# A change to a kernel

A Trainium2 kernel in raw Bass. Each change is traced through the code before it is run; then its result is given, and at the end why.

## The inputs

The reference program's inputs, by name, type and shape:

~~~text
x: float32 [4, 256, 256]
ctx_512: float32 [4, 64, 64]
g_xattn: float32 [4]
g_ffn: float32 [4]
L0_xattn_Wq: float32 [2048, 256]
L0_xattn_w_kc_q: float32 [16, 128, 192]
L0_xattn_w_kc_kv: float32 [16, 128, 64]
L0_xattn_W_qr: float32 [16, 192, 64]
L0_xattn_W_kr: float32 [16, 64, 64]
L0_xattn_Wo: float32 [256, 2048]
L0_ffn_gate_w: float32 [16, 256]
L0_ffn_gate_b: float32 [16]
L0_ffn_w1: float32 [16, 176, 256]
L0_ffn_b1: float32 [16, 176]
L0_ffn_w2: float32 [16, 256, 176]
L0_ffn_b2: float32 [16, 256]
L0_ffn_w3: float32 [16, 176, 256]
L0_ffn_b3: float32 [16, 176]
L0_ffn_ws1: float32 [352, 256]
L0_ffn_bs1: float32 [352]
L0_ffn_ws2: float32 [256, 352]
L0_ffn_bs2: float32 [256]
L0_ffn_ws3: float32 [352, 256]
L0_ffn_bs3: float32 [352]
L1_xattn_Wq: float32 [2048, 256]
L1_xattn_w_kc_q: float32 [16, 128, 192]
L1_xattn_w_kc_kv: float32 [16, 128, 64]
L1_xattn_W_qr: float32 [16, 192, 64]
L1_xattn_W_kr: float32 [16, 64, 64]
L1_xattn_Wo: float32 [256, 2048]
L1_ffn_w1: float32 [1024, 256]
L1_ffn_b1: float32 [1024]
L1_ffn_w2: float32 [256, 1024]
L1_ffn_b2: float32 [256]
L2_xattn_Wq: float32 [256, 256]
L2_xattn_Wkv_expand: float32 [512, 64]
L2_xattn_Wout: float32 [256, 256]
L2_ffn_weight: float32 [256, 256]
L2_ffn_bias: float32 [256]
L3_xattn_Wq: float32 [256, 256]
L3_xattn_Wkv_expand: float32 [512, 64]
L3_xattn_Wout: float32 [256, 256]
L3_ffn_gate_w: float32 [256, 8]
L3_ffn_w_gate_up: float32 [8, 256, 1024]
L3_ffn_w_down: float32 [8, 512, 256]
L3_ffn_shared_gate_up: float32 [256, 1024]
L3_ffn_shared_down: float32 [512, 256]
~~~

## The kernel

This version passes the check below. Parts that the changes do not touch are left out, as marked.

~~~python
from contextlib import ExitStack
import numpy as np
import concourse.bass as bass
from concourse import mybir
P = 128
F32 = mybir.dt.float32
F32R = mybir.dt.float32r
BF16 = mybir.dt.bfloat16
I32 = mybir.dt.int32
ALU = mybir.AluOpType
ACT = mybir.ActivationFunctionType
AX = mybir.AxisListType.X
B, S, D = 4, 256, 256
L, DC = 64, 64
T = B * S // P
TB = S // P
KD = D // P
H = 16
NP = H // 2
# ... lines 20 to 31 left out
ROT, CQ, R, K = 96, 192, 64, 128
# ... lines 33 to 49 left out
        self.sem, self.n, self.grow = sem, 0, None
# ... lines 51 to 54 left out
    def wait(self, eng, n=None):
# ... lines 56 to 67 left out
def program(nc, A, out, DR):
    with ExitStack() as top:
        phase = [""]
        def sbuf(ctx, name, shape, dt=F32):
            return ctx.enter_context(nc.sbuf_tensor(phase[0] + name, shape, dt))
        def kept(ctx, name, shape, dt=F32):
# ... lines 74 to 76 left out
        def psum(ctx, name, shape, dt=F32):
            return ctx.enter_context(nc.psum_tensor(phase[0] + name, shape, dt))
        used = []
        def sem(ctx, name):
            used.append(nc.alloc_semaphore(phase[0] + name))
            return used[-1]
# ... lines 83 to 86 left out
        X = sbuf(top, "X", [P, T, D])
        XN = sbuf(top, "XN", [P, T, D])
        IDENT = sbuf(top, "IDENT", [P, P])
# ... lines 90 to 92 left out
        GATE = sbuf(top, "GATE", [P, 8])
# ... lines 94 to 208 left out
        def latent_rope(Y, AT):
            with ExitStack() as ctx:
# ... lines 211 to 220 left out
                SM = sbuf(ctx, "SM", [P, 4, H])
                DIFF = XN[:, 0:4, :].rearrange("p t d -> p (t d)")
                PROB = XN[:, 4:8, :].rearrange("p t d -> p (t d)")
                def wide(ap):
                    return ap.rearrange("p (n l) -> p n l", l=L)
                QB = psum(ctx, "QB", [P, 4, 512])
                ST = psum(ctx, "ST", [P, 2, HALF])
                TR = psum(ctx, "TR", [P, 2, 512])
# ... lines 229 to 242 left out
                smax = sem(ctx, "row_max")
                shifted = sem(ctx, "shifted")
                expd = sem(ctx, "exponentials")
                ssum = sem(ctx, "row_sums")
                normed = sem(ctx, "probabilities")
# ... lines 248 to 266 left out
                with nc.Block() as block:
# ... lines 268 to 284 left out
                        def add(p, g):
                            pool.wait_ge(rope_mul, MULS * p + 2 * (g + 1))
                            for q in range(2):
                                pool.tensor_tensor(RP[:, q, g, :], RP[:, q, g, :], RS[:, g, 1 - q, :], ALU.add).then_inc(rope_add, 1)
# ... lines 289 to 313 left out
                    def _(act):
# ... lines 315 to 326 left out
                        def key_value_weights(p):
                            for k in range(2):
                                src, dst = gy_slot(k, p, 0)
                                act.wait_ge(gy_ps, 2 * p + k + 1)
                                act.activation(dst, src, ACT.Copy).then_inc(gy_hi, 1)
                        def keys(p, t):
                            act.wait_ge(keys_ps, 3 * p + t + 1)
                            act.activation(U[:, t, :, :].rearrange("p b l -> p (b l)"), TR[:, t % 2, :], ACT.Copy).then_inc(keys_out, 1)
# ... lines 335 to 376 left out
                    def _(dve):
# ... lines 378 to 383 left out
                        def key_value_weights(p):
                            for k in range(2):
                                src, high = gy_slot(k, p, 0)
                                src, low = gy_slot(k, p, 1)
                                dve.wait_ge(gy_hi, 2 * p + k + 1)
                                dve.tensor_tensor(low, src, high.bitcast(F32), ALU.subtract).then_inc(gy_lo, 1)
                        def mul(p, g, fresh=False):
                            def by_place(ap):
                                return ap.rearrange("p q (b s) -> p q b s", b=2)
                            src = by_place(QB[:, 2 * g:2 * g + 2, :])
# ... lines 394 to 417 left out
                        def sums(p):
                            dve.wait_ge(expd, p + 1)
                            dve.tensor_reduce(SM[:, 1, :], wide(DIFF), AX, ALU.add).then_inc(ssum, 1)
                            dve.wait_ge(ssum, 2 * p + 1)
                            dve.reciprocal(SM[:, 2, :], SM[:, 1, :]).then_inc(ssum, 1)
# ... lines 423 to 445 left out
                    def _(pe):
# ... lines 447 to 469 left out
                        def key_value_weights(p, age):
                            pe.wait_ge(w_lo[1], p + 1)
                            pe.wait_ge(w_lo[2], p + 1)
                            if age > 1:
                                pe.wait_ge(shifted, p - 1)
                            if age > 2:
                                pe.wait_ge(at_lo, p - 2)
                            mm3(pe, TR[:, 0, 0:2 * CQ], both(lambda i: w(O_KR, P, i)), both(lambda i: w(O_QR, 2 * CQ, i))).then_inc(gy_ps, 1)
# ... lines 478 to 480 left out
                        def keys(p, t):
                            if t == 0:
                                pe.wait_ge(gy_lo, 2 * p + 2)
                            if t == 2:
                                pe.wait_ge(keys_out, 3 * p + 1)
                            mm3(pe, TR[:, t % 2, :], both(lambda i: G[i][:, P * t:P * (t + 1)]), both(lambda i: KVB[i][:, :, :].rearrange("p b l -> p (b l)"))).then_inc(keys_ps, 1)
# ... lines 487 to 512 left out
                        def turn(p, last=False):
                            pe.wait_ge(normed, p + 1)
                            if not last:
                                pe.wait_ge(shifted, p + 2)
                            else:
                                pe.wait_ge(at_lo, p)
                            for t in range(T):
                                turn = pe.transpose(TR[:, t // 4, (t % 4) * P:(t % 4 + 1) * P], PROB[:, t * P:(t + 1) * P], IDENT[:, :])
                            turn.then_inc(turned, 1)
# ... lines 522 to 542 left out
                        pe.wait_ge(at_lo, NP - 2)
# ... lines 544 to 546 left out
        def latent_out(Y, AT, gate):
            with ExitStack() as ctx:
                Z = split(ctx, "Z", [P, 2, NP * D])
                ZP = psum(ctx, "ZP", [P, 4, 512])
                OP = psum(ctx, "OP", [P, 2, 512])
                z_ps, z_hi, z_lo = sem(ctx, "z_in_psum"), sem(ctx, "z_hi"), sem(ctx, "z_lo")
                out_ps, added, stats = sem(ctx, "out_in_psum"), sem(ctx, "added"), sem(ctx, "measured")
                ROUNDS = NP // 2
                with nc.Block() as block:
                    @block.tensor
                    def _(pe):
                        def values(b):
                            for r in range(ROUNDS):
# ... lines 560 to 562 left out
                                for q in range(2):
                                    pair = 2 * r + q
                                    last = mm3(pe, ZP[:, n % 4, q * D:(q + 1) * D], (KVB[0][:, b, :], KVB[1][:, b, :]),
                                               (Y[0][:, pair * D:(pair + 1) * D], Y[1][:, pair * D:(pair + 1) * D]))
                                last.then_inc(z_ps, 1)
                        values(0)
                        for b in range(B):
# ... lines 570 to 572 left out
                            for t in range(TB * b, TB * (b + 1)):
                                if t >= 2:
                                    pe.wait_ge(added, t - 1)
                                for pair in range(NP):
                                    at = slice(pair * B * S + t * P, pair * B * S + (t + 1) * P)
                                    last = mm3(pe, OP[:, t % 2, 0:D], (AT[0][:, at], AT[1][:, at]),
                                               (Z[0][:, b % 2, pair * D:(pair + 1) * D], Z[1][:, b % 2, pair * D:(pair + 1) * D]), first=pair == 0, last=pair == NP - 1)
                                last.then_inc(out_ps, 1)
                    @block.scalar
                    def _(act):
                        for n in range(B * ROUNDS):
                            b, r = divmod(n, ROUNDS)
                            act.wait_ge(z_ps, n + 1)
                            if b >= 2:
                                act.wait_ge(out_ps, TB * (b - 1))
                            act.activation(Z[0][:, b % 2, 2 * r * D:2 * (r + 1) * D], ZP[:, n % 4, :], ACT.Copy).then_inc(z_hi, 1)
                    @block.vector
                    def _(dve):
# ... lines 591 to 597 left out
                        for b in range(B):
                            if b + 1 < B:
                                low(b + 1)
                            for t in range(TB * b, TB * (b + 1)):
                                dve.wait_ge(out_ps, t + 1)
                                dve.scalar_tensor_tensor(out=X[:, t, :], in0=OP[:, t % 2, 0:D], scalar=GATE[:, gate:gate + 1], in1=X[:, t, :],
                                                         op0=ALU.mult, op1=ALU.add).then_inc(added, 1)
                                dve.wait_ge(added, t + 1)
                                measure(dve, stats, t)
        def latent_chain(GS, Y, W, SUM, stage_in, scatter, scattered):
            with ExitStack() as ctx:
# ... lines 609 to 614 left out
                GB = psum(ctx, "GB", [P, 4, 512])
                nrm = norm(ctx, "a1", [GB[:, j, :] for j in range(4)])
                W2 = (W, WB)
                ROUNDS = NP // 2
# ... lines 619 to 627 left out
                whole, added, measured, stats = (sem(ctx, s) for s in ("sums_whole", "sums_added", "measured", "stats"))
# ... lines 629 to 634 left out
                with nc.Block() as block:
                    @block.sync
                    def _(sp):
                        for g in range(ROUNDS):
                            for c, rows, cols in SECTIONS if g > 0 else ():
                                if g >= 2:
                                    sp.wait_ge((kr_ps, bt_ps, y_ps)[c], g - 1)
                                sp.dma_start(W2[g % 2][0:rows, :, cols], A["L1_pairs"][2 * g:2 * g + 2, 0:rows, cols].rearrange("a p n -> p a n")).then_inc(w_in[c][g % 2], 16)
                        for i in range(2):
                            sp.wait_ge(sums_done[i], 16 * ((TILES0 + 1 - i) // 2))
                        for half in range(2):
                            tiles = slice(T // 2 * half, T // 2 * (half + 1))
                            for dst, src in ((SUM, "sum_a"), (XN, "sum_b")):
                                sp.dma_start(dst[:, tiles, :], DR[src].rearrange("(t p) d -> p t d", p=P)[:, tiles, :]).then_inc(taken[half], 16)
# ... lines 649 to 658 left out
                    def _(act):
                        for g in range(ROUNDS):
# ... lines 661 to 663 left out
                            act.activation(KR[:, :, :].rearrange("p a n -> p (a n)"), PB[:, 1, :], ACT.Copy).then_inc(kr_sb, 1)
                            act.wait_ge(y_ps, g + 1)
                            act.activation(y_part(g, 0), PB[:, 3, :], ACT.Copy).then_inc(y_hi, 1)
                            for h in range(4):
                                act.wait_ge(g_ps, 4 * g + h + 1)
                                act.activation(g_part(g, h, 0), g_bank(h), ACT.Copy).then_inc(g_hi, 1)
# ... lines 670 to 673 left out
                    def _(dve):
# ... lines 675 to 689 left out
                        for t in range(T):
                            dve.wait_ge(whole, t + 1)
                            dve.tensor_tensor(X[:, t, :], X[:, t, :], XN[:, t, :], ALU.add).then_inc(added, 1)
                            dve.wait_ge(added, t + 1)
# ... lines 694 to 697 left out
                    def _(pe):
                        def step(g):
                            def w(a, c, n, rows=P):
                                return W2[g % 2][0:rows, a, c:c + n]
# ... lines 702 to 751 left out
        def attend(tag, GS, values, gate, scale, causal, ahead=()):
            with ExitStack() as ctx:
                Z = split(ctx, "Z", [P, 2, NP * D])
                DIFF = XN[:, :, :].rearrange("p t d -> p (t d)").rearrange("p (a n) -> p a n", a=2)
                PROB = sbuf(ctx, "PROB", [P, 2, H * L])
                AT = split(ctx, "ATT", [P, 2, NP * P])
                SM = sbuf(ctx, "SM", [P, 2, 3, H])
                SC = psum(ctx, "SC", [P, 2, 512])
                TR = psum(ctx, "TR", [P, 2, 512])
                ZP = psum(ctx, "ZP", [P, 2, 512])
                OP = psum(ctx, "OP", [P, 2, 512])
                scored = sem(ctx, f"{tag}_scored")
                smax, shifted, expd, ssum, normed = (sem(ctx, f"{tag}_{s}") for s in ("row_max", "shifted", "exponentials", "row_sums", "probabilities"))
                turned, at_hi, at_lo = (sem(ctx, f"{tag}_{s}") for s in ("turned", "at_hi", "at_lo"))
                z_ps, z_hi, z_lo = (sem(ctx, f"{tag}_{s}") for s in ("z_in_psum", "z_hi", "z_lo"))
                out_ps, added = sem(ctx, f"{tag}_out_in_psum"), sem(ctx, f"{tag}_added")
                stats = sem(ctx, f"{tag}_stats")
                fetched = sem(ctx, f"{tag}_fetched")
                ROUNDS = NP // 2
                def masks(t):
                    return causal and t % TB == 0
                def wide(ap):
                    return ap.rearrange("p (h l) -> p h l", l=L)
                def flat(bank):
                    return bank[:, :, :].rearrange("p a n -> p (a n)")
                with nc.Block() as block:
# ... lines 778 to 782 left out
                    def _(pe):
                        def score(t):
                            b = t // TB
                            if t >= 1:
                                pe.wait_ge(shifted, t)
                            for j in range(2):
                                if masks(t):
                                    pe.matmul(SC[:, j, :].rearrange("p (h l) -> p h l", l=L), IDENTB[:, :], MASK[:, :].unsqueeze(1).broadcast_to((P, 8, L)), start=True, stop=False)
# ... lines 791 to 802 left out
                        def turn(t):
                            pe.wait_ge(normed, t + 1)
                            if t >= 1:
                                pe.wait_ge(at_lo, t)
                            for pair in range(NP):
                                last = pe.transpose(TR[:, pair // 4, (pair % 4) * P:(pair % 4 + 1) * P], PROB[:, t % 2, pair * P:(pair + 1) * P], IDENT[:, :])
                            last.then_inc(turned, 1)
                        def mix(t):
                            pe.wait_ge(at_lo, t + 1)
                            pe.wait_ge(z_lo, ROUNDS * (t // TB + 1))
                            if t >= 2:
                                pe.wait_ge(added, t - 1)
                            for pair in range(NP):
                                last = mm3(pe, OP[:, t % 2, 0:D], (AT[0][:, t % 2, pair * P:(pair + 1) * P], AT[1][:, t % 2, pair * P:(pair + 1) * P]),
                                           (Z[0][:, t // TB % 2, pair * D:(pair + 1) * D], Z[1][:, t // TB % 2, pair * D:(pair + 1) * D]), first=pair == 0, last=pair == NP - 1)
                            last.then_inc(out_ps, 1)
                        for i in range(T + 2):
# ... lines 820 to 822 left out
                            if 1 <= i <= T:
                                turn(i - 1)
# ... lines 825 to 829 left out
                    def _(act):
                        def z_high(n):
                            b, r = divmod(n, ROUNDS)
                            act.wait_ge(z_ps, n + 1)
                            if b >= 2:
                                act.wait_ge(out_ps, TB * (b - 1))
                            act.activation(Z[0][:, b % 2, 2 * r * D:2 * (r + 1) * D], ZP[:, n % 2, :], ACT.Copy).then_inc(z_hi, 1)
                        for i in range(T + 1):
                            if i < T:
                                z_high(2 * i)
                                act.wait_ge(shifted, i + 1)
                                act.activation(DIFF[:, i % 2, :], DIFF[:, i % 2, :], ACT.Exp, scale=scale).then_inc(expd, 1)
                            if i >= 1:
                                act.wait_ge(turned, i)
                                if i >= 3:
                                    act.wait_ge(out_ps, i - 2)
                                act.activation(AT[0][:, (i - 1) % 2, :], flat(TR), ACT.Copy).then_inc(at_hi, 1)
# ... lines 847 to 849 left out
                    def _(pool):
                        for t in range(T):
                            pool.wait_ge(ssum, 2 * t + 2)
                            if t >= 2:
                                pool.wait_ge(turned, t - 1)
                            pool.tensor_tensor(wide(PROB[:, t % 2, :]), wide(DIFF[:, t % 2, :]), SM[:, t % 2, 2, :].unsqueeze(2).broadcast_to((P, H, L)), ALU.mult).then_inc(normed, 1)
                    @block.vector
                    def _(dve):
# ... lines 858 to 862 left out
                        def shift(t):
                            dve.wait_ge(scored, t + 1)
                            src = wide(flat(SC))
                            if t >= 2:
                                dve.wait_ge(normed, t - 1)
                            dve.tensor_reduce(SM[:, t % 2, 0, :], src, AX, ALU.max).then_inc(smax, 1)
                            dve.wait_ge(smax, t + 1)
                            dve.tensor_tensor(wide(DIFF[:, t % 2, :]), src, SM[:, t % 2, 0, :].unsqueeze(2).broadcast_to((P, H, L)), ALU.subtract).then_inc(shifted, 1)
                        def sums(t):
                            dve.wait_ge(expd, t + 1)
                            dve.tensor_reduce(SM[:, t % 2, 1, :], wide(DIFF[:, t % 2, :]), AX, ALU.add).then_inc(ssum, 1)
                            dve.wait_ge(ssum, 2 * t + 1)
                            dve.reciprocal(SM[:, t % 2, 2, :], SM[:, t % 2, 1, :]).then_inc(ssum, 1)
                        def add(t):
                            dve.wait_ge(out_ps, t + 1)
                            dve.scalar_tensor_tensor(out=X[:, t, :], in0=OP[:, t % 2, 0:D], scalar=GATE[:, gate:gate + 1], in1=X[:, t, :],
                                                     op0=ALU.mult, op1=ALU.add).then_inc(added, 1)
                            dve.wait_ge(added, t + 1)
                            measure(dve, stats, t)
                        for i in range(T + 2):
                            if i >= 3:
                                add(i - 3)
                            if i < T:
                                shift(i)
                                z_low(2 * i)
                                sums(i)
                            if 1 <= i <= T:
                                at = (i - 1) % 2
                                dve.wait_ge(at_hi, i)
                                dve.tensor_tensor(AT[1][:, at, :], flat(TR), AT[0][:, at, :].bitcast(F32), ALU.subtract).then_inc(at_lo, 1)
                            if i < T:
# ... lines 894 to 911 stand in the diff
                OP = psum(ctx, "OP", [P, 512])
                nrm = norm(ctx, tag, [SC[:, j, :] for j in range(4)])
                w_hi, w_lo = sem(ctx, f"{tag}_w_hi"), sem(ctx, f"{tag}_w_lo")
                kv_ps, k_hi, k_lo, v_out = (sem(ctx, f"{tag}_{s}") for s in ("kv_in_psum", "k_hi", "k_lo", "v_out"))
                v_clear = sem(ctx, f"{tag}_v_clear")
# ... lines 917 to 929 stand in the diff
                    return SC[:, 2 * (t % 2):2 * (t % 2) + 2, :].rearrange("p a n -> p (a n)")
                def spread(dst, src):
                    return (dst.rearrange("p (h l) -> p h l", h=8), src.bitcast(F32).unsqueeze(1).broadcast_to((P, 8, L)),
                            MASKH[:, :].unsqueeze(2).broadcast_to((P, 8, L)), ALU.mult)
                def keys_at(b, j):
                    return slice(j * B * L + b * L, j * B * L + (b + 1) * L)
                with nc.Block() as block:
                    @block.tensor
                    def _(pe):
                        pe.wait_ge(w_lo, 1)
                        latent = [part[:, 0:2 * B * L].rearrange("p (b a l) -> p b a l", b=B, a=2)[:, :, 0, :] for part in CWS]
                        for j in range(2):
                            c = 2 * B * L + j * P
                            last = mm3(pe, TR[:, 0, j * B * L:(j + 1) * B * L].rearrange("p (b l) -> p b l", b=B), (CWS[0][:, c:c + P], CWS[1][:, c:c + P]), latent)
                        last.then_inc(kv_ps, 1)
                        for b in range(B):
                            twice = [part[:, 2 * b * L:2 * (b + 1) * L] for part in CWS]
                            c = 2 * B * L + D
                            last = mm3(pe, VBANK[b // 2][:, (b % 2) * D:(b % 2 + 1) * D], twice, (CWS[0][:, c:c + D], CWS[1][:, c:c + D]))
# ... lines 949 to 959 left out
                            for k in range(KD):
                                last = mm3(pe, QBANK[u], (WQ[0][:, k, j * P:(j + 1) * P], WQ[1][:, k, j * P:(j + 1) * P]),
                                           (xt[0][:, k, half * HALF:(half + 1) * HALF], xt[1][:, k, half * HALF:(half + 1) * HALF]), first=k == 0, last=k == KD - 1)
                            last.then_inc(q_ps, 1)
                        def score(t):
                            b, masked = t // TB, t % TB == 0
                            pe.wait_ge(q_lo, 2 * (t // 4 + 1))
                            pe.wait_ge(kb_hi, 2 * (b + 1))
                            pe.wait_ge(kb_lo, 2 * (b + 1))
                            if t >= 2:
                                pe.wait_ge(shifted, t - 1)
                            for j in range(2):
                                dst = SC[:, 2 * (t % 2) + j, :]
                                if masked:
                                    pe.matmul(dst.rearrange("p (h l) -> p h l", l=L), IDENTB[:, :], MASK[:, :].unsqueeze(1).broadcast_to((P, 8, L)), start=True, stop=False)
                                last = mm3(pe, dst, (QT[0][:, j, t * P:(t + 1) * P], QT[1][:, j, t * P:(t + 1) * P]),
# ... lines 976 to 1014 stand in the diff
                        act.activation(CWS[0][:, :], CW[:, :], ACT.Copy).then_inc(w_hi, 1)
# ... lines 1016 to 1029 stand in the diff
                            half, j = divmod(u, 2)
# ... lines 1031 to 1048 stand in the diff
                    @block.gpsimd
# ... lines 1050 to 1065 stand in the diff
                        dve.wait_ge(k_hi, 1)
                        dve.tensor_tensor(KL[:, :], TR[:, 0, :], KH[:, :].bitcast(F32), ALU.subtract).then_inc(k_lo, 1)
                        dve.wait_ge(k_lo, 1)
                        def keys(b):
                            for j in range(2):
                                dve.tensor_tensor(*spread(KB[0][:, b, j, :], KH[:, keys_at(b, j)])).then_inc(kb_hi, 1)
                        keys(0)
                        nrm["vector_low"](dve)
                        for u in range(4):
                            half, j = divmod(u, 2)
                            at = slice(half * HALF, (half + 1) * HALF)
                            dve.wait_ge(q_hi, u + 1)
# ... lines 1078 to 1111 stand in the diff
                LE = sbuf(ctx, "LE", [P, 2048])
                WQT = sbuf(ctx, "WQT", [P, 2, 2048], F32R)
                ASUM = sbuf(ctx, "ASUM", [P, 2])
                THR = sbuf(ctx, "THR", [P, 2, 2])
                B1 = sbuf(ctx, "B1", [P, NF])
                B2 = sbuf(ctx, "B2", [P, D])
                B2G = sbuf(ctx, "B2G", [P, D])
                HF = sbuf(ctx, "HF", [P, 2, HALF])
                HS = split(ctx, "HS", [P, NF, B * S])
                UP = psum(ctx, "UP", [P, 4, 512])
                NB = psum(ctx, "NB", [P, 4, 512])
                nrm = norm(ctx, "f1", [NB[:, j, :] for j in range(4)])
                b_in, fetched = sem(ctx, "b_in"), sem(ctx, "fetched")
                quant = Count(sem(ctx, "quantise_steps"))
                sums_ready, mean_ps = sem(ctx, "sums_ready"), sem(ctx, "mean_in_psum")
                wq_ready = sem(ctx, "ternary_ready")
                b2_ready, b2_added = sem(ctx, "b2_ready"), sem(ctx, "b2_added")
                up_done, gelu_done, h_hi, h_lo = (sem(ctx, s) for s in ("up_done", "gelu_done", "h_hi", "h_lo"))
                down_done, added, stats = sem(ctx, "down_done"), sem(ctx, "added"), sem(ctx, "measured")
                CHUNKS = [(half, f) for half in range(2) for f in range(NF)]
                with nc.Block() as block:
# ... lines 1133 to 1138 left out
                    def _(pool):
                        pool.wait_ge(b2_ready, 1)
                        pool.wait_ge(nrm["xn_ready"], T)
                        pool.tensor_tensor(X[:, :, :], X[:, :, :], B2G[:, :].unsqueeze(1).broadcast_to((P, T, D)), ALU.add).then_inc(b2_added, 1)
                    @block.vector
                    def _(dve):
                        for i in range(2):
                            dve.tensor_reduce(ASUM[:, i:i + 1], WT[:, i, :], AX, ALU.add, apply_absolute_value=True).then_inc(sums_ready, 1)
# ... lines 1147 to 1160 left out
                        dve.tensor_scalar(B2G[:, :], B2[:, :], GATE[:, gate:gate + 1], None, ALU.mult).then_inc(b2_ready, 1)
# ... lines 1162 to 1168 left out
                        def add(t):
                            if t == 0:
                                dve.wait_ge(b2_added, 1)
                            dve.wait_ge(down_done, t + 1)
                            dve.scalar_tensor_tensor(out=X[:, t, :], in0=NB[:, t % 4, 0:D], scalar=GATE[:, gate:gate + 1], in1=X[:, t, :],
                                                     op0=ALU.mult, op1=ALU.add).then_inc(added, 1)
                            dve.wait_ge(added, t + 1)
                            measure(dve, stats, t)
# ... lines 1177 to 1191 left out
                    def _(pe):
# ... lines 1193 to 1206 left out
                        for t in range(T):
                            pe.wait_ge(h_lo, NF * (t // 4 + 1))
                            if t >= 4:
                                pe.wait_ge(added, t - 3)
# ... lines 1211 to 1214 left out
        def int8(gate, ahead):
            with ExitStack() as ctx:
# ... lines 1217 to 1236 left out
                OP = psum(ctx, "OP", [P, 4, 512])
# ... lines 1238 to 1243 left out
                out_ps, added = sem(ctx, "out_in_psum"), sem(ctx, "added")
                bias_ready, bias_added = sem(ctx, "bias_ready"), sem(ctx, "bias_added")
                ysteps, stats = sem(ctx, "scaled"), sem(ctx, "measured")
                def rounded(dve, count, dst, tmp, src, inv):
                    count.inc(dve.tensor_scalar(tmp, src, inv, MAGIC, ALU.mult, ALU.add))
# ... lines 1249 to 1251 left out
                    return dve.tensor_scalar(dst, tmp, -128.0, None, ALU.max)
                with nc.Block() as block:
# ... lines 1254 to 1259 left out
                    def _(pool):
                        pool.wait_ge(bias_ready, 1)
                        pool.wait_ge(nrm["xn_ready"], T)
                        pool.tensor_tensor(X[:, :, :], X[:, :, :], BIG[:, :].unsqueeze(1).broadcast_to((P, T, D)), ALU.add).then_inc(bias_added, 1)
                        pool.wait_ge(bias_added, 1)
                        for t in range(T):
                            pool.wait_ge(ysteps, t + 1)
                            pool.tensor_tensor(X[:, t, :], X[:, t, :], YS[:, t % 4, :], ALU.add).then_inc(added, 1)
                    @block.scalar
                    def _(act):
                        nrm["deviation"](act)
                        for h in range(2):
                            act.wait_ge(xt_ps, h + 1)
                            act.activation(XQT[:, :, h * HALF:(h + 1) * HALF], TP[:, h, :].rearrange("p (k n) -> p k n", k=KD), ACT.Copy).then_inc(xt_sb, 1)
                        act.wait_ge(wt_ps, 1)
                        act.activation(WQT[:, :, :].rearrange("p k o -> p (k o)"), WP[:, :], ACT.Copy).then_inc(wt_ready, 1)
                    @block.vector
                    def _(dve):
                        nrm["vector"](dve)
                        for h in range(2):
                            t4 = slice(4 * h, 4 * h + 4)
                            dve.wait_ge(nrm["xn_ready"], 4 * (h + 1))
                            xst.inc(dve.tensor_reduce(XM[:, 0, t4], XN[:, t4, :], AX, ALU.max, apply_absolute_value=True))
# ... lines 1283 to 1285 left out
                            xst.inc(dve.reciprocal(XM[:, 2, t4], XM[:, 1, t4]))
# ... lines 1287 to 1294 left out
                        wst.inc(dve.tensor_reduce(WM[:, 0, :], WF[:, :, :], AX, ALU.max, apply_absolute_value=True))
# ... lines 1296 to 1302 left out
                        dve.tensor_copy(IDENTR[:, :], IDENT[:, :]).then_inc(ws_ready, 1)
# ... lines 1304 to 1306 left out
                        wst.inc(dve.reciprocal(WM[:, 3, :], WM[:, 2, :]))
# ... lines 1308 to 1310 left out
                        dve.tensor_scalar(BIG[:, :], BI[:, :], GATE[:, gate:gate + 1], None, ALU.mult).then_inc(bias_ready, 1)
                        dve.wait_ge(ws_ps, 1)
                        wst.inc(dve.tensor_scalar(WSB[:, :], SP[:, 0:D], GATE[:, gate:gate + 1], None, ALU.mult))
                        wst.wait(dve)
                        for t in range(T):
                            dve.wait_ge(out_ps, t + 1)
                            if t >= 4:
                                dve.wait_ge(added, t - 3)
                            dve.scalar_tensor_tensor(out=YS[:, t % 4, :], in0=OP[:, t % 4, 0:D], scalar=XM[:, 1, t:t + 1], in1=WSB[:, :],
                                                     op0=ALU.mult, op1=ALU.mult).then_inc(ysteps, 1)
                            if t >= 2:
                                dve.wait_ge(added, t - 1)
                                measure(dve, stats, t - 2)
                        for t in (T - 2, T - 1):
                            dve.wait_ge(added, t + 1)
                            measure(dve, stats, t)
                    @block.tensor
                    def _(pe):
# ... lines 1329 to 1347 left out
                        for t in range(T):
# ... lines 1349 to 1351 left out
                            for k in range(KD):
                                last = pe.matmul(OP[:, t % 4, 0:D], XQT[:, k, t * P:(t + 1) * P], WQT[:, k, :], start=k == 0, stop=k == KD - 1)
                            last.then_inc(out_ps, 1)
        def routed(gate):
# ... lines 1356 to 1358 left out
            with ExitStack() as ctx:
# ... lines 1360 to 1376 left out
                SM = sbuf(ctx, "SM", [P, 6, T])
# ... lines 1378 to 1389 left out
                GU = psum(ctx, "GU", [P, 2, 512])
                DN = psum(ctx, "DN", [P, 2, 512])
# ... lines 1392 to 1416 left out
                with nc.Block() as block:
                    @block.sync
                    def _(sp):
# ... lines 1420 to 1428 left out
                        for i in range(NT):
# ... lines 1430 to 1432 left out
                            if i == NB - 1:
                                sp.wait_ge(shared_added, T)
                                sp.dma_start(out.rearrange("(t p) d -> p t d", p=P), X[:, :, :]).then_inc(stored, 16)
                        sp.wait_ge(stored, 16)
                    @block.gpsimd
                    def _(pool):
# ... lines 1439 to 1441 left out
                        for k in range(2):
                            pool.tensor_copy(XE[:, k, :, D:D + 1].bitcast(I32), IDS[:, :].unsqueeze(2)).then_inc(ids_set, 1)
# ... lines 1444 to 1461 left out
                    def _(act):
# ... lines 1463 to 1465 left out
                        for j in (0, 2):
                            act.wait_ge(xt_turned, j + 1)
                            act.activation(XTF[:, 0, half(j)], NBANK[j], ACT.Copy).then_inc(xt_a, 1)
# ... lines 1469 to 1475 left out
                        def h_copy(n):
# ... lines 1477 to 1479 left out
                            act.activation(HT[:, n % 2, :], HP[:, :], ACT.Copy).then_inc(h_out, 1)
                        for n in range(ITEMS):
                            silu(n)
                            h_copy(n)
                            if n == 0:
                                act.activation(XE[:, 1, :, 0:D], XE[:, 0, :, 0:D], ACT.Copy).then_inc(copied, 1)
                    @block.vector
                    def _(dve):
# ... lines 1488 to 1525 left out
                        def weigh():
# ... lines 1527 to 1534 left out
                            dve.tensor_reduce(XE[:, :, :, D + 1:D + 2].rearrange("p k t o -> p k (t o)"), WEIGHTS[:, :, :, :], AX, ALU.add).then_inc(weights_ready, 1)
# ... lines 1536 to 1563 left out
                        def finish(n):
                            dve.wait_ge(down_done, n + 1)
                            src = DN[:, n % 2, 0:D]
# ... lines 1567 to 1661 left out
        def routed_many(gate, STAGE, MARKED, YB, IDX, stage_in):
            E, NT, NB, NY, HID, ROW = E0, TILES0, 12, 23, HID0, ROW0
# ... lines 1664 to 1688 left out
            with ExitStack() as ctx:
# ... lines 1690 to 1695 left out
                GB = sbuf(ctx, "GB", [P, 2, 2 * HID])
# ... lines 1697 to 1710 left out
                SM = sbuf(ctx, "SM", [P, 5, T])
# ... lines 1712 to 1727 left out
                GU = psum(ctx, "GU", [P, 2, 512])
                DN = psum(ctx, "DN", [P, 2, 512])
# ... lines 1730 to 1771 left out
                with nc.Block() as block:
# ... lines 1773 to 1791 left out
                    def _(pool):
# ... lines 1793 to 1824 left out
                        added = 0
# ... lines 1826 to 1836 left out
                    def _(act):
# ... lines 1838 to 1845 left out
                        def silu(n):
# ... lines 1847 to 1853 left out
                            src = GU[:, 0, 0:2 * HID] if kind == "shared" else GB[:, n % 2, 0:HID]
# ... lines 1855 to 1881 left out
                    def _(dve):
# ... lines 1883 to 1897 left out
                        def wide(ap):
                            return ap.unsqueeze(2).broadcast_to((P, T, E))
# ... lines 1900 to 1902 left out
                        def probabilities():
# ... lines 1904 to 1986 left out
                        def full(n):
# ... lines 1988 to 1993 left out
                            src = GU[:, 1, 0:2 * HID] if kind == "shared" else GB[:, n % 2, HID:2 * HID]
# ... lines 1995 to 2148 left out
        with ExitStack() as ctx:
# ... lines 2150 to 2152 left out
            AT = split(ctx, "AT", [P, NP * B * S])
# ... lines 2154 to 2168 left out
        with ExitStack() as mid:
            CW = sbuf(mid, "CW", [DC, 2 * B * L + 2 * D])
            QO = sbuf(mid, "QO", [P, 4, D])
# ... lines 2172 to 2233 left out
def pairs(Wq, w_kc_q, w_kc_kv, W_qr, W_kr, Wo):
    w = np.zeros((NP, P, PAIR_END), np.float32)
    for h in range(H):
# ... lines 2237 to 2239 left out
        rows = slice(R * j, R * (j + 1))
# ... lines 2241 to 2258 left out
def expert_weights(a):
    def up(g, u):
        return np.concatenate([g.T.reshape(KD, P, -1), u.T.reshape(KD, P, -1)], 2).transpose(1, 0, 2).reshape(P, -1)
    def down(w, b, chunks):
        rows = np.zeros((chunks * P, D), np.float32)
# ... lines 2264 to 2313 left out
~~~

## The check

Each version is built for the chip and then run in the instruction-level simulator with its race detector on. The run must end, and the outputs must be finite and agree with the reference within bounds. A version can fail by a data race, a semaphore race, a deadlock, NaN or inf, wrong values, a read of memory that it has not written, or a refusal by the build. The simulator fills memory that was never written with NaN and refuses most reads of bytes that still belong to an earlier tile. The race detector takes semaphore waits and drains, with what follows from them, as order. Queue order serves between TensorE's matmuls and transposes, except in the row-tile case below; on another engine it does not order a compute instruction's write after an earlier compute instruction's read, whatever the distance. It also counts as data races, when nothing orders them, two engines on one PSUM bank and 32-partition quadrant, reads included; two matmuls from different row tiles of one tiling mode into one bank and quadrant; and two Pool instructions in which different Q7 cores both read or both write the same 16 partitions, the cores being counted from each operand's start partition. A wait on an engine's compute instruction covers its earlier compute instructions. Most reads of SBUF or PSUM bytes last written under another tensor's name are refused, padding included.

## Change 1, to the kernel above

~~~diff
--- before.py
+++ after.py
@@ -894,18 +894,20 @@
                                 z_low(2 * i + 1)
                         add(T - 1)
         def plain_attend(tag, gate, CW, QO, MASKH):
+            VW = 34
             with ExitStack() as ctx:
                 CWS = split(ctx, "CWS", [DC, 2 * B * L + 2 * D])
                 WQ = split(ctx, "WQ", [P, 2, D])
                 KH = sbuf(ctx, "KH", [P, 2 * B * L], F32R)
                 KL = sbuf(ctx, "KL", [P, 2 * B * L], F32R)
                 KB = split(ctx, "KB", [P, B, 2, 512])
-                VP = sbuf(ctx, "VP", [P, B, 2, 640])
+                VB = sbuf(ctx, "VB", [P, B, NP, VW])
                 QT = split(ctx, "QT", [P, 2, B * S])
                 E = sbuf(ctx, "E", [P, 4, H * L])
-                AT = sbuf(ctx, "AT", [P, 2, NP, S])
-                CTS = sbuf(ctx, "CTS", [P, 2, 2, S])
-                SM = sbuf(ctx, "SM", [P, 2, 3, H])
+                AT = sbuf(ctx, "AT", [P, 2, NP, P])
+                CN = sbuf(ctx, "CN", [P, 2, D])
+                CTS = sbuf(ctx, "CTS", [P, 2, D])
+                SM = sbuf(ctx, "SM", [P, 2, 2, H])
                 SC = psum(ctx, "SC", [P, 4, 512])
                 TR = psum(ctx, "TR", [P, 2, 512])
                 CT = psum(ctx, "CT", [P, 512])
@@ -917,13 +919,16 @@
                 kb_hi, kb_lo = sem(ctx, f"{tag}_kb_hi"), sem(ctx, f"{tag}_kb_lo")
                 q_ps, q_hi, q_lo = (sem(ctx, f"{tag}_q_{s}") for s in ("in_psum", "hi", "lo"))
                 scored = sem(ctx, f"{tag}_scored")
-                smax, shifted, expd, ssum, normed = (sem(ctx, f"{tag}_{s}") for s in ("row_max", "shifted", "exponentials", "row_sums", "probabilities"))
+                smax, shifted, expd = (sem(ctx, f"{tag}_{s}") for s in ("row_max", "shifted", "exponentials"))
                 turned, at_out = sem(ctx, f"{tag}_turned"), sem(ctx, f"{tag}_at_out")
-                ctx_ps, ct_out = sem(ctx, f"{tag}_context_in_psum"), sem(ctx, f"{tag}_context_out")
+                ctx_ps, inverse, scaled = (sem(ctx, f"{tag}_{s}") for s in ("context_in_psum", "sums_inverted", "context_scaled"))
+                ct_turned, ct_out = sem(ctx, f"{tag}_context_turned"), sem(ctx, f"{tag}_context_out")
                 out_ps, added, stats = (sem(ctx, f"{tag}_{s}") for s in ("out_in_psum", "added", "measured"))
                 QBANK = (TR[:, 0, :], TR[:, 1, :], CT[:, :], OP[:, :])
                 VBANK = (TR[:, 1, :], CT[:, :])
-                STEPS = T + 5
+                CX = CT[:, 0:NP * VW].rearrange("p (q n) -> p q n", q=NP)
+                CONTEXT, SUMS = CX[:, :, 0:32].rearrange("p q (a c) -> p q a c", a=2), CX[:, :, 32:34]
+                STEPS = T + 2
                 def wide(ap):
                     return ap.rearrange("p (h l) -> p h l", l=L)
                 def scores(t):
@@ -976,39 +981,45 @@
                                            (KB[0][:, b, j, :], KB[1][:, b, j, :]), first=not masked)
                             last.then_inc(scored, 1)
                         def turn(t):
-                            pe.wait_ge(normed, t + 1)
+                            pe.wait_ge(expd, t + 1)
                             if t >= 1:
                                 pe.wait_ge(at_out, t)
                             for pair in range(NP):
                                 last = pe.transpose(TR[:, pair // 4, (pair % 4) * P:(pair % 4 + 1) * P], E[:, t % 4, pair * P:(pair + 1) * P], IDENT[:, :])
                             last.then_inc(turned, 1)
-                        def context(b):
-                            pe.wait_ge(at_out, TB * (b + 1))
-                            if b == 0:
+                        def context(t):
+                            pe.wait_ge(at_out, t + 1)
+                            if t == 0:
                                 pe.wait_ge(v_out, 2 * B)
+                                pe.wait_ge(q_lo, 4)
                             else:
-                                pe.wait_ge(ct_out, b)
-                            for j in range(2):
-                                for q in range(4):
-                                    last = pe.matmul(CT[:, j * S:(j + 1) * S], VP[:, b, j, q * P:(q + 1) * P], AT[:, b % 2, 4 * j + q, :], start=q == 0, stop=q == 3)
+                                pe.wait_ge(scaled, t)
+                            for pair in range(NP):
+                                last = pe.matmul(CX[:, pair, :], AT[:, t % 2, pair, :], VB[:, t // TB, pair, :], start=True, stop=True)
                             last.then_inc(ctx_ps, 1)
-                        def project(b):
-                            pe.wait_ge(ct_out, b + 1)
-                            if b >= 1:
-                                pe.wait_ge(added, TB * b)
-                            for t in range(TB * b, TB * (b + 1)):
-                                for j in range(2):
-                                    last = pe.matmul(OP[:, (t % 2) * D:(t % 2 + 1) * D], CTS[:, b % 2, j, (t % 2) * P:(t % 2 + 1) * P], QO[:, 2 + j, :], start=j == 0, stop=j == 1)
+                        def turn_context(t):
+                            pe.wait_ge(scaled, t + 1)
+                            if t >= 1:
+                                pe.wait_ge(added, t)
+                            for j in range(KD):
+                                last = pe.transpose(OP[:, j * P:(j + 1) * P], CN[:, t % 2, j * P:(j + 1) * P], IDENT[:, :])
+                            last.then_inc(ct_turned, 1)
+                        def project(t):
+                            pe.wait_ge(ct_out, t + 1)
+                            for j in range(KD):
+                                last = pe.matmul(OP[:, D:2 * D], CTS[:, t % 2, j * P:(j + 1) * P], QO[:, 2 + j, :], start=j == 0, stop=j == KD - 1)
                             last.then_inc(out_ps, 1)
                         for i in range(STEPS):
                             if i < T:
                                 score(i)
-                            if i >= 4 and i % 2 == 0 and (i - 4) // 2 < B:
-                                context((i - 4) // 2)
-                            if 2 <= i < T + 2:
-                                turn(i - 2)
-                            if i >= 5 and i % 2 == 1 and (i - 5) // 2 < B:
-                                project((i - 5) // 2)
+                            if 2 <= i:
+                                turn_context(i - 2)
+                            if 1 <= i <= T:
+                                turn(i - 1)
+                            if 2 <= i:
+                                project(i - 2)
+                            if 1 <= i <= T:
+                                context(i - 1)
                     @block.scalar
                     def _(act):
                         nrm["deviation"](act)
@@ -1016,14 +1027,14 @@
                         act.activation(WQ[0][:, :, :], QO[:, 0:2, :], ACT.Copy).then_inc(w_hi, 1)
                         act.wait_ge(kv_ps, 1)
                         act.activation(KH[:, :], TR[:, 0, :], ACT.Copy).then_inc(k_hi, 1)
-                        act.wait_ge(v_clear, 1)
+                        act.wait_ge(v_clear, 3)
                         for n in range(2):
                             act.wait_ge(kv_ps, n + 2)
                             for b in (2 * n, 2 * n + 1):
                                 for a in range(2):
                                     rows = slice(64 * a, 64 * a + 64)
-                                    src = VBANK[n][rows, (b % 2) * D:(b % 2 + 1) * D].rearrange("p (j q a c) -> p j q a c", j=2, q=4, a=2)[:, :, :, a, :]
-                                    dst = VP[rows, b, :, :].rearrange("p j (q r) -> p j q r", q=4)[:, :, :, a * 16:(a + 1) * 16]
+                                    src = VBANK[n][rows, (b % 2) * D:(b % 2 + 1) * D].rearrange("p (q a c) -> p q a c", q=NP, a=2)[:, :, a, :]
+                                    dst = VB[rows, b, :, a * 16:(a + 1) * 16]
                                     act.activation(dst, src, ACT.Copy).then_inc(v_out, 1)
                         nrm["scalar"](act)
                         for u in range(4):
@@ -1031,18 +1042,18 @@
                             act.wait_ge(q_ps, u + 1)
                             act.activation(QT[0][:, j, half * HALF:(half + 1) * HALF], QBANK[u], ACT.Copy).then_inc(q_hi, 1)
                         for i in range(STEPS):
-                            if i >= 4 and i % 2 == 0 and (i - 4) // 2 < B:
-                                b = (i - 4) // 2
-                                act.wait_ge(ctx_ps, b + 1)
-                                if b >= 2:
-                                    act.wait_ge(out_ps, b - 1)
-                                act.activation(CTS[:, b % 2, :, :].rearrange("p j n -> p (j n)"), CT[:, :], ACT.Copy).then_inc(ct_out, 1)
-                            if 2 <= i < T + 2:
+                            if 2 <= i:
                                 t = i - 2
+                                act.wait_ge(ct_turned, t + 1)
+                                if t >= 2:
+                                    act.wait_ge(out_ps, t - 1)
+                                act.activation(CTS[:, t % 2, :], OP[:, 0:D], ACT.Copy).then_inc(ct_out, 1)
+                            if 1 <= i <= T:
+                                t = i - 1
                                 act.wait_ge(turned, t + 1)
-                                if t // TB >= 2:
-                                    act.wait_ge(ctx_ps, t // TB - 1)
-                                act.activation(AT[:, t // TB % 2, :, (t % TB) * P:(t % TB + 1) * P], TR[:, :, :].rearrange("p a (q n) -> p (a q) n", q=4), ACT.Copy).then_inc(at_out, 1)
+                                if t >= 2:
+                                    act.wait_ge(ctx_ps, t - 1)
+                                act.activation(AT[:, t % 2, :, :], TR[:, :, :].rearrange("p a (q n) -> p (a q) n", q=4), ACT.Copy).then_inc(at_out, 1)
                             if i < T:
                                 act.wait_ge(shifted, i + 1)
                                 act.activation(E[:, i % 4, :], E[:, i % 4, :], ACT.Exp, scale=0.25).then_inc(expd, 1)
@@ -1050,16 +1061,19 @@
                     def _(pool):
                         pool.wait_ge(w_hi, 1)
                         pool.tensor_tensor(CWS[1][:, :], CW[:, :], CWS[0][:, :].bitcast(F32), ALU.subtract).then_inc(w_lo, 1)
-                        pool.memset(VP[:, :, :, :].rearrange("p b j n -> p (b j n)"), 0.0).then_inc(v_clear, 1)
+                        pool.memset(VB[:, :, :, :].rearrange("p b q n -> p (b q n)"), 0.0).then_inc(v_clear, 1)
+                        pool.wait_ge(v_clear, 1)
+                        for a in range(2):
+                            pool.memset(VB[64 * a:64 * a + 64, :, :, 32 + a:33 + a], 1.0).then_inc(v_clear, 1)
+                        pool.wait_ge(v_clear, 3)
                         pool.wait_ge(w_hi, 2)
                         pool.tensor_tensor(WQ[1][:, :, :], QO[:, 0:2, :], WQ[0][:, :, :].bitcast(F32), ALU.subtract).then_inc(w_lo, 1)
                         pool.wait_ge(k_lo, 1)
                         for b in range(B):
                             for j in range(2):
+                                if b > 0:
+                                    pool.tensor_tensor(*spread(KB[0][:, b, j, :], KH[:, keys_at(b, j)])).then_inc(kb_hi, 1)
                                 pool.tensor_tensor(*spread(KB[1][:, b, j, :], KL[:, keys_at(b, j)])).then_inc(kb_lo, 1)
-                        for t in range(T):
-                            pool.wait_ge(ssum, 2 * t + 2)
-                            pool.tensor_tensor(wide(E[:, t % 4, :]), wide(E[:, t % 4, :]), SM[:, t % 2, 2, :].unsqueeze(2).broadcast_to((P, H, L)), ALU.mult).then_inc(normed, 1)
                     @block.vector
                     def _(dve):
                         nrm["vector"](dve)
@@ -1078,34 +1092,32 @@
                             dve.tensor_tensor(QT[1][:, j, at], QBANK[u], QT[0][:, j, at].bitcast(F32), ALU.subtract).then_inc(q_lo, 1)
                         def shift(t):
                             dve.wait_ge(scored, t + 1)
-                            if t >= 2:
-                                dve.wait_ge(normed, t - 1)
                             if t >= 4:
                                 dve.wait_ge(turned, t - 3)
                             dve.tensor_reduce(SM[:, t % 2, 0, :], wide(scores(t)), AX, ALU.max).then_inc(smax, 1)
                             dve.wait_ge(smax, t + 1)
                             dve.tensor_tensor(wide(E[:, t % 4, :]), wide(scores(t)), SM[:, t % 2, 0, :].unsqueeze(2).broadcast_to((P, H, L)), ALU.subtract).then_inc(shifted, 1)
-                        def sums(t):
-                            dve.wait_ge(expd, t + 1)
-                            dve.tensor_reduce(SM[:, t % 2, 1, :], wide(E[:, t % 4, :]), AX, ALU.add).then_inc(ssum, 1)
-                            dve.wait_ge(ssum, 2 * t + 1)
-                            dve.reciprocal(SM[:, t % 2, 2, :], SM[:, t % 2, 1, :]).then_inc(ssum, 1)
+                        def scale(t):
+                            dve.wait_ge(ctx_ps, t + 1)
+                            if t >= 2:
+                                dve.wait_ge(ct_turned, t - 1)
+                            dve.reciprocal(SM[:, t % 2, 1, :].rearrange("p (q a) -> p q a", a=2), SUMS).then_inc(inverse, 1)
+                            dve.wait_ge(inverse, t + 1)
+                            dve.tensor_tensor(CN[:, t % 2, :].rearrange("p (q a c) -> p q a c", q=NP, a=2), CONTEXT,
+                                              SM[:, t % 2, 1, :].rearrange("p (q a) -> p q a", a=2).unsqueeze(3).broadcast_to((P, NP, 2, 16)), ALU.mult).then_inc(scaled, 1)
                         def add(t):
-                            dve.wait_ge(out_ps, t // TB + 1)
-                            dve.scalar_tensor_tensor(out=X[:, t, :], in0=OP[:, (t % 2) * D:(t % 2 + 1) * D], scalar=GATE[:, gate:gate + 1], in1=X[:, t, :],
+                            dve.wait_ge(out_ps, t + 1)
+                            dve.scalar_tensor_tensor(out=X[:, t, :], in0=OP[:, D:2 * D], scalar=GATE[:, gate:gate + 1], in1=X[:, t, :],
                                                      op0=ALU.mult, op1=ALU.add).then_inc(added, 1)
                             dve.wait_ge(added, t + 1)
                             measure(dve, stats, t)
                         for i in range(STEPS):
-                            if 1 <= i <= T:
-                                sums(i - 1)
+                            if 2 <= i:
+                                scale(i - 2)
                             if i < T:
                                 shift(i)
-                            if i % 2 == 0 and i // 2 + 1 < B:
-                                keys(i // 2 + 1)
-                            if i >= 6 and i % 2 == 0:
-                                add(i - 6)
-                                add(i - 5)
+                            if 2 <= i:
+                                add(i - 2)
         def ternary(gate, WT, ahead):
             NF = 8
             with ExitStack() as ctx:
~~~

### Trace

**1. Hunks in order.**
- Buffers: VP becomes VB [P,B,8,34]; AT becomes [P,2,8,128]; CN is new; CTS is [P,2,256]; SM is [P,2,2,16].
- Semaphores: `ssum`, `normed` go; `inverse`, `scaled`, `ct_turned` come. CX, CONTEXT and SUMS are views of bank CT. STEPS is 10.
- PE: `turn` waits on `expd`; `context`, `turn_context` and `project` run per tile, in banks CT and OP.
- ACT: waits `v_clear` 3, fills VB, copies OP to CTS and TR to AT.
- Pool: one full memset, two memsets of ones, `KB[0]` for b > 0 with `kb_hi`; normalisation removed.
- DVE: `scale` replaces `sums`; `keys(b)` for b > 0 removed; `add` reads `OP[:, D:2 * D]`.

**2. Are the 34 columns the right values?** `AT[:, t % 2, pair, :]` is [128 rows (a,l), 128 tokens] and VB is [128, 34], so the output is [tokens, 34]. Rows 64a to 64a+63 carry V in columns 16a to 16a+15 and 1.0 in column 32+a; the zero memset fills the rest. Columns 32 and 33 are therefore the exponential sums of heads 2q and 2q+1. CN is in (q a c) order, 8·2·16 = 256, and `QO[:, 2 + j, :]` takes 128 features per j, the order that the old j, q, a, c packing had. Normalising after the product is the same arithmetic. Each sum holds exp(0) = 1, so the reciprocal is finite.

**3. Operand legality.** CX uses 8·34 = 272 of 512 fp32 columns in one bank. Each context matmul has `start=True, stop=True`, so the bit clearing that the Trainium skill's PSUM page describes loses nothing: no group is left open. The product reads CONTEXT from PSUM and SM from SBUF, so only one tensor input is in PSUM, as that page demands. The output and the operands have shape [P,8,2,16]. Pool touches SBUF only.

**4. Q7 cores on the new memsets.** `VB[64 * a:64 * a + 64, ...]` with a=1 starts at partition 64, so core 0 writes partitions 64-79, where core 4 wrote in the full memset. `pool.wait_ge(v_clear, 1)` separates them. The next full-width Pool write, `WQ[1]`, would again use core 4 there; `pool.wait_ge(v_clear, 3)` precedes it. ACT waits for 3 before it writes VB, and `context(0)` waits `v_out` 8, so the ones and zeros have landed before PE reads them.

**5. Removed `normed` waits: does SM slot 0 get overwritten too early?** shift(2) writes `SM[:, 0, 0, :]`, which shift(0)'s subtraction read on the same engine; queue order does not serve there. DVE waits `scored` 3, and score(2) on PE waits `shifted` 1. That chain covers the read, and in general score(t) waits t-1. SM row 1: scale(2) waits `ctx_ps` 3, and context(2) waited `scaled` 2, past scale(0).

**6. E.** shift(4) rewrites slot 0 and waits `turned` 1, the PE read of tile 0, itself after exp(0). The Pool read-modify-write is gone, so nothing else touches E.

**7. Double buffers.** CN: scale(2) waits `ct_turned` 1. CTS: the copy for t=2 waits `out_ps` 1. AT: t=2 waits `ctx_ps` 1. Each names the reader of two tiles back.

**8. Banks.** CT: context(1) waits `scaled` 1, after both DVE reads. The first context also meets Q unit 2 in CT; `pe.wait_ge(q_lo, 4)` covers that and unit 3 in OP. TR at turn(0): `expd` 1 follows `scored` 1, which follows `q_lo` 2, so units 0 and 1 are read out. OP: turn_context(1) waits `added` 1, and ACT's read of tile 0 was waited for by project(0) through `ct_out` 1. project(t) writes the other half only after ACT's read. The clash of ACT, DVE and PE on that bank is excluded in every direction.

**9. Deadlock, by hand.** i=0: score(0), shift(0), exp(0). i=1: score(1), turn(0), ACT copies AT, context(0). i=2: DVE scale(0) after `ctx_ps` 1; PE score(2), turn_context(0), turn(1), project(0) after ACT's `ct_out` 1; DVE shift(2), then add(0). i=3: turn_context(1) needs `added` 1, from DVE's i=2, and `scaled` 2, from its i=3, which needs only context(1) of PE's i=2. At i=9, turn_context(7), project(7), scale(7) and add(7) close the counts at 8. No cycle is found.

**10. `kb_hi` now has two producers.** DVE's `keys(0)` adds 2; Pool adds 6 for b = 1 to 3. Both start from `k_lo` 1, and nothing orders Pool's increments after DVE's. Can `pe.wait_ge(kb_hi, 2)` at score(0) be met by Pool's two increments for b=1 while `KB[0][:, 0]` is unwritten? Before it stands `pe.wait_ge(q_lo, 2 * (t // 4 + 1))`. `q_lo` is raised on DVE after `keys(0)`, and a wait on an engine's compute instruction covers its earlier compute instructions. So both DVE increments are already known to PE; value 4 then means two from Pool, both of b=1, and 8 means all. The data is safe.

**11. Is it still a semaphore race?** Taken alone, a count of 2 or 4 admits several mixes of DVE and Pool increments. With the `q_lo` order taken into account, only one mix remains for 4, 6 and 8, and the wait for 2 is already met on arrival. A detector that follows what comes from earlier waits has no alternative mix to report; one that judges the semaphore by itself would. In the likely timing DVE's two come first as well: Pool does two `kb_lo` operations before its first `kb_hi`.

**12. Pool's KB operands.** `KB[0][:, b, j, :]` for b > 0 is written only by Pool now. KH is complete through ACT's `k_hi`, which DVE awaited before raising `k_lo`. The form of `spread` is the one that Pool already uses for `KB[1]`. The waits between V banks and Q units (lines 949 to 959) are not printed and not altered.

**13. Weighing.** No fault is certain. The riskiest new access is PE's read of `KB[0]` under the shared counter `kb_hi`; the line that closes it is `pe.wait_ge(q_lo, 2 * (t // 4 + 1))` ahead of it. If the version fails, a semaphore race on `kb_hi` is the likeliest report. The forecast is a pass, with that reservation.

Verdict before the run: it passes the check (chance of passing: 60 in 100).

### Result

The version passed the check. It also gave the right result on a Trainium2 chip.

## Why change 1 passed

A near version failed with a data race:

~~~text
RaceCondition: Serialization hazard (Pool instruction with Q7 core 0 writing SBUF partitions 64-79 then Pool instruction with Q7 core 4 writing SBUF partitions 64-79): the earlier instruction is Pool instruction #245 and engine Pool is only synchronized with Pool instructions through #243 when the current instruction issues; two Q7 cores both reading, or both writing, the same 16 SBUF partitions at the same time can corrupt data and hang the Pool engine (seen on trn2 hardware). Make the Pool engine wait for the earlier instruction's completion before it issues the current one.
Earlier instruction:
[cut]
~~~

From that version to this one:

~~~diff
--- before.py
+++ after.py
@@ -1066,4 +1066,5 @@
                         for a in range(2):
                             pool.memset(VB[64 * a:64 * a + 64, :, :, 32 + a:33 + a], 1.0).then_inc(v_clear, 1)
+                        pool.wait_ge(v_clear, 3)
                         pool.wait_ge(w_hi, 2)
                         pool.tensor_tensor(WQ[1][:, :, :], QO[:, 0:2, :], WQ[0][:, :, :].bitcast(F32), ALU.subtract).then_inc(w_lo, 1)
~~~

The place most easily broken is the new pair of half-height memsets on Pool. In `pool.memset(VB[64 * a:64 * a + 64, :, :, 32 + a:33 + a], 1.0)` with a=1 the operand starts at partition 64, so Q7 core 0 serves partitions 64-79. In a full-height Pool instruction core 4 serves them. The rule, from the message, is that two cores must not both write (or both read) the same 16 partitions unless Pool has waited for the earlier instruction; the count from the operand's start partition is given with the check.

Two boundaries need a wait. `pool.wait_ge(v_clear, 1)` parts the full memset from the ones. The added `pool.wait_ge(v_clear, 3)` parts the ones from the full-height `WQ[1]` subtraction.

The near version lacks only that second line. Its message names core 0 writing 64-79, then core 4 writing 64-79, with Pool synchronized through #243 while the earlier instruction is #245. That fits the a=1 memset followed by `WQ[1]`; the operands are cut, so the pair is likely rather than named. `pool.wait_ge(w_hi, 2)` waits on ScalarE and covers no Pool memset. The different tensors VB and WQ do not matter: the partitions are what clash.

The trace in hindsight. Step 4 decided it: it named both boundaries, the cores 0 and 4, partitions 64-79, and the wait that closes each. Recounted: 8·34 = 272 columns; `v_clear` reaches 1 + 2 = 3; `kb_hi` reaches 2 + 6 = 8; `v_out` reaches 2·2·2 = 8; STEPS is 8 + 2 = 10.

The result settles the doubt of steps 10, 11 and 13 for this checker: the two producers of `kb_hi` were not reported, in keeping with the order that `q_lo` gives. Step 12 leaned partly on Pool already using that `spread` form, and left lines 949 to 959 unseen. The fault that step 13 held possible, a semaphore race on `kb_hi`, was not reported for the passing version.

To carry over. When a change adds a Pool instruction whose operand starts at a partition other than 0, check the Pool instructions on both sides of it, whatever tensors they touch, for a wait on Pool's own completion wherever different Q7 cores would both read or both write the same 16 partitions.
